# A change to a kernel

A Trainium2 kernel in raw Bass. Each change is traced through the code before it is run; then its result is given, and at the end why.

## The inputs

From the reference program:

~~~python
kernel_name = 'mk_gnn_preln_d2_gnn_r8_118a41'
~~~

The reference program's inputs, by name, type and shape:

~~~text
x: float32 [12500, 128]
src: int32 [200000]
dst: int32 [200000]
edge_attr_50: float32 [200000, 50]
L0_gnn_W_rel: float32 [128, 128]
L0_gnn_W_root: float32 [128, 128]
L0_gnn_b_rel: float32 [128]
L1_gnn_We1: float32 [50, 128]
L1_gnn_be1: float32 [128]
L1_gnn_We2: float32 [128, 128]
L1_gnn_be2: float32 [128]
L1_gnn_Wn1: float32 [128, 128]
L1_gnn_bn1: float32 [128]
L1_gnn_Wn2: float32 [128, 128]
L1_gnn_bn2: float32 [128]
~~~

## The kernel

This version passes the check below.

~~~python
from contextlib import ExitStack
import concourse.bass as bass
from concourse import mybir
F32 = mybir.dt.float32
I32 = mybir.dt.int32
ALU = mybir.AluOpType
ACT = mybir.ActivationFunctionType
AX = mybir.AxisListType
P = 128
N_NODES = 12500
N_EDGES = 200000
D = 128
D_EDGE = 50
EPS = 1e-5
TB = 4
BLOCK = TB * P
N_BLOCKS = -(-N_EDGES // BLOCK)
U = 17
ITERS = N_BLOCKS // U
assert ITERS * U == N_BLOCKS
GROUPS = -(-N_NODES // BLOCK)
N_PAD = GROUPS * BLOCK
BLOCKS_PAD = 512
BASE_MAX = N_PAD - P
HALF = 9
GB = 3
G = -(-U // GB)
N_SUMS = ITERS * G
assert G % 2 == 0 and HALF % GB == 0 and U == (G - 1) * GB + 2
H_SETS = 5
assert GROUPS % H_SETS == 0
H_BY_ACT = (3, 4)
LATE = GROUPS - (ITERS - 1)
LATE_STEPS = -(-GROUPS // LATE)
assert LATE > 0 and BASE_MAX > N_NODES and LATE * LATE_STEPS - GROUPS < LATE
def build(nc, x, src_cols, dst_cols, dst_blocks, ef_blocks, w_rel_t, w_root_t, b_rel, we1, be1, we2, be2,
          wn1, bn1, wn2, bn2, out):
    h_rows = nc.dram_tensor("h_rows", (N_PAD, D), F32, kind="Internal").ap()
    h1_rows = nc.dram_tensor("h1_rows", (N_PAD, D), F32, kind="Internal").ap()
    y_rows = nc.dram_tensor("y_rows", (N_PAD, D), F32, kind="Internal").ap()
    lo_dram = nc.dram_tensor("lo_dram", (P, BLOCKS_PAD // P), I32, kind="Internal").ap()
    hi_dram = nc.dram_tensor("hi_dram", (P, BLOCKS_PAD // P), I32, kind="Internal").ap()
    def node_group(rows, g):
        return rows.rearrange("(g t p) f -> g p t f", t=TB, p=P)[bass.ds(g, 1)].rearrange("g p t f -> p (g t) f")
    with ExitStack() as ctx:
        def sb(name, shape, dt=F32):
            return ctx.enter_context(nc.sbuf_tensor(name, shape, dt))
        def bank(name):
            return ctx.enter_context(nc.psum_tensor(name, [P, TB * P], F32))
        def sem(name):
            return ctx.enter_context(nc.semaphore(name))
        agg = [sb("agg0", [P, N_PAD]), sb("agg1", [P, N_PAD])]
        rows = sb("rows", [P, U, TB, D])
        onehot = sb("onehot", [P, 2, GB * TB, P])
        idx = sb("idx", [P, U * TB], I32)
        dst_sb = sb("dst_sb", [P, N_BLOCKS, TB], I32)
        dst_rel = sb("dst_rel", [P, N_BLOCKS + GB, TB])
        blk_sb = agg[1][:, 0:BLOCKS_PAD // P * BLOCK].bitcast(I32).rearrange("p (c e) -> p c e", e=BLOCK)
        lo_sb = sb("lo_sb", [P, BLOCKS_PAD // P], I32)
        hi_sb = sb("hi_sb", [P, BLOCKS_PAD // P], I32)
        base_all = sb("base_all", [P, BLOCKS_PAD], I32)
        hi_row = sb("hi_row", [1, BLOCKS_PAD], I32)
        sum_base = sb("sum_base", [P, N_SUMS], I32)
        sum_hi = sb("sum_hi", [1, N_SUMS], I32)
        base_row = sb("base_row", [1, N_SUMS], I32)
        diff_row = sb("diff_row", [1, N_SUMS], I32)
        due_row = sb("due_row", [1, N_SUMS], I32)
        span = sb("span", [1, 2], I32)
        plan = sb("plan", [1, 2], I32)
        iota_i = sb("iota_i", [P, P], I32)
        part_i = sb("part_i", [P, 1], I32)
        iota_f = sb("iota_f", [P, P])
        part_f = sb("part_f", [P, 1])
        ident = sb("ident", [P, P])
        eps = sb("eps", [P, 1])
        w_rel_sb, w_root_sb = sb("w_rel_sb", [D, D]), sb("w_root_sb", [D, D])
        we1_sb, we2_sb = sb("we1_sb", [D_EDGE, D]), sb("we2_sb", [D, D])
        wn1_sb, wn2_sb = sb("wn1_sb", [D, D]), sb("wn2_sb", [D, D])
        be1_col, be2_col, bn1_col = sb("be1_col", [D, 1]), sb("be2_col", [D, 1]), sb("bn1_col", [D, 1])
        b_rel_all, bn2_all = sb("b_rel_all", [P, D]), sb("bn2_all", [P, D])
        e_stats, e_mv = sb("e_stats", [P, U, TB, 6]), sb("e_mv", [P, U, TB, 2])
        e_std, e_rstd, e_shift = sb("e_std", [P, U, TB]), sb("e_rstd", [P, U, TB]), sb("e_shift", [P, U, TB])
        n_stats, n_mv = sb("n_stats", [P, LATE, TB, 6]), sb("n_mv", [P, LATE, TB, 2])
        n_std, n_rstd = sb("n_std", [P, LATE, TB]), sb("n_rstd", [P, LATE, TB])
        n_shift = sb("n_shift", [P, LATE, TB])
        xs, ys = sb("xs", [P, LATE, TB, D]), sb("ys", [P, LATE, TB, D])
        def node_sets(name, k):
            return [sb(name, [P, TB, D])[:, :, :]] + [rows[:, (LATE - 1) * k + r, :, :] for r in range(LATE - 1)]
        def flat(sets):
            return [s.rearrange("p t f -> p (t f)") for s in sets]
        node_work = sb("node_work", [P, 3, BLOCK])
        def work_sets(k):
            return [node_work[:, k, :].rearrange("p (t f) -> p t f", t=TB),
                    *(rows[:, (LATE - 1) * k + r, :, :] for r in range(LATE - 1))]
        hs, h1s = work_sets(0)[0], work_sets(1)
        hT, aggT = flat(node_sets("hT", 3)), flat(work_sets(2))
        ef = [sb("ef_a", [D_EDGE, GB, BLOCK])[:, :, :], node_work[0:D_EDGE, :, :]]
        hidden = sb("hidden", [P, 2, BLOCK])
        iota_ps = bank("iota_ps")
        seg_ps = bank("seg")
        hid_ps = [bank("hid_a"), bank("hid_b"), bank("hid_c")]
        ew_ps = [bank("ew_a"), bank("ew_b")]
        node = bank("node")
        seg = [[seg_ps, ew_ps[0]], [seg_ps, seg_ps]]
        node_t, node_o = [node, hid_ps[0], ew_ps[0]], [node, hid_ps[1], ew_ps[1]]
        weights = agg[0][:, 0:2 * BLOCK].rearrange("p (b e) -> p b e", e=BLOCK)
        h_table = agg[1]
        h_x = [xs[:, 0, :, :], xs[:, 1, :, :], xs[:, 2, :, :], hs, h1s[0]]
        h_out = [ys[:, 0, :, :], ys[:, 1, :, :], ys[:, 2, :, :],
                 *(s.rearrange("p (t f) -> p t f", t=TB) for s in (hT[0], aggT[0]))]
        h_turn = [*hid_ps, *ew_ps]
        assert LATE <= 3
        s_idx_a, s_idx_b = sem("s_idx_a"), sem("s_idx_b")
        s_dst, s_blk, s_lo_out, s_hi_out = sem("s_dst"), sem("s_blk"), sem("s_lo_out"), sem("s_hi_out")
        s_lohi, s_lohi_back = sem("s_lohi"), sem("s_lohi_back")
        s_wts = sem("s_wts")
        s_iota, s_const, s_setup, s_plan = sem("s_iota"), sem("s_const"), sem("s_setup"), sem("s_plan")
        s_ident, s_pass = sem("s_ident"), sem("s_pass")
        s_rows = [[sem(f"s_rows{l}_{g}") for g in range(G)] for l in range(2)]
        s_seg = [sem("s_seg_done0"), sem("s_seg_done1")]
        s_acc = [sem("s_acc_done0"), sem("s_acc_done1")]
        s_onehot = sem("s_onehot")
        s_bn, s_recip = sem("s_bn"), sem("s_recip")
        s_stats, s_std, s_shift, s_h = sem("s_stats"), sem("s_std"), sem("s_shift"), sem("s_h")
        s_ef = [sem("s_ef_a"), sem("s_ef_b")]
        s_hid, s_silu, s_ew, s_msg = sem("s_hid_done"), sem("s_silu"), sem("s_ew_done"), sem("s_msg")
        s_ew_t, s_weights = sem("s_ew_turned"), sem("s_weights")
        s_nx, s_nT, s_nbias = sem("s_nx"), sem("s_nT"), sem("s_nbias")
        s_nx1 = sem("s_nx1")
        s_nbn, s_nstats, s_nstd, s_nrecip = sem("s_nbn"), sem("s_nstats"), sem("s_nstd"), sem("s_nrecip")
        s_nshift = sem("s_nshift")
        s_no, s_nh1, s_ny, s_h1_out, s_y_out = sem("s_no"), sem("s_nh1"), sem("s_ny"), sem("s_h1_out"), sem("s_y_out")
        s_my, s_mhid, s_msilu, s_mo, s_mbias = sem("s_my"), sem("s_mhid"), sem("s_msilu"), sem("s_mo"), sem("s_mbias")
        s_mout, s_out = sem("s_mout"), sem("s_out")
        s_hx = [sem(f"s_hx{r}") for r in range(H_SETS)]
        s_hbn, s_hstats, s_hstd, s_hrecip = sem("s_hbn"), sem("s_hstats"), sem("s_hstd"), sem("s_hrecip")
        s_hshift, s_hh, s_hturn = sem("s_hshift"), sem("s_hh"), sem("s_hturn")
        s_hcopy = [sem(f"s_hcopy{r}") for r in range(H_SETS)]
        s_hstore = [sem(f"s_hstore{r}") for r in range(H_SETS)]
        block = ctx.enter_context(nc.Block())
        N_WTS = 11
        def blocks_of(g):
            return range(g * GB, min((g + 1) * GB, U))
        def landed(i, g):
            share = 16 * TB * len(blocks_of(g))
            return i * share + share
        def summed(i, g):
            return i * G + (G + g + 1)
        def hold(eng, s, value):
            eng.wait_ge(s, value)
            eng.nop(nofuse=True)
        def load_plan(eng):
            eng.wait_ge(s_plan, 1)
            passes = eng.value_load(plan[0:1, 0:1], min_val=1, max_val=-(-N_PAD // P) + 1)
            n_late = eng.value_load(plan[0:1, 1:2], min_val=1, max_val=LATE_STEPS)
            return passes, n_late
        def loop_group(it):
            return (it + (GROUPS - 1)) % GROUPS
        def late_groups(j):
            return [(j * LATE + (GROUPS - LATE + r)) % GROUPS for r in range(LATE)]
        def side_by_side(updates):
            for u in sorted(updates[0]):
                for steps in updates:
                    steps[u]()
        def updates(layer, passes, n_late):
            return passes * (ITERS - 1 + layer) + n_late * LATE
        @block.sync
        def _(sp):
            def load_idx(it, first, last, s):
                sp.dma_start(idx[:, first * TB:last * TB],
                             src_cols[:, bass.ds(it * (U * TB) + first * TB, (last - first) * TB)]).then_inc(s, 16)
            load_idx(0, 0, HALF, s_idx_a)
            load_idx(0, HALF, U, s_idx_b)
            sp.dma_start(blk_sb[:, :, :], dst_blocks.rearrange("p (c e) -> p c e", e=BLOCK)).then_inc(s_blk, 16)
            def load_h(k, r):
                sp.dma_start(h_x[r], node_group(x, k * H_SETS + r)).then_inc(s_hx[r], 16)
            def store_h(k, r):
                hold(sp, s_hh, k * H_SETS + (r + 1))
                sp.dma_start(node_group(h_rows, k * H_SETS + r), h_out[r]).then_inc(s_hstore[r], 16)
            for r in range(H_SETS):
                load_h(0, r)
            sp.dma_start(dst_sb[:, :, :], dst_cols.rearrange("p (k t) -> p k t", t=TB)).then_inc(s_dst, 16)
            for dst, w in ((w_rel_sb, w_rel_t), (w_root_sb, w_root_t), (we1_sb, we1), (we2_sb, we2),
                           (wn1_sb, wn1), (wn2_sb, wn2), (be1_col, be1), (be2_col, be2), (bn1_col, bn1)):
                sp.dma_start(dst[:, :], w).then_inc(s_wts, 16)
            for dst, b in ((b_rel_all, b_rel), (bn2_all, bn2)):
                sp.dma_start(dst[:, :], b.to_broadcast([P, D])).then_inc(s_wts, 16)
            sp.wait_ge(s_lohi, 2)
            sp.dma_start(lo_dram, lo_sb[:, :]).then_inc(s_lo_out, 16)
            sp.dma_start(hi_dram, hi_sb[:, :]).then_inc(s_hi_out, 16)
            lo_row = lo_dram.rearrange("p c -> (p c)").rearrange("(a k) -> a k", a=1)
            sp.wait_ge(s_lo_out, 16)
            sp.dma_start(base_all[:, :], lo_row.to_broadcast([P, BLOCKS_PAD])).then_inc(s_lohi_back, 16)
            sp.wait_ge(s_hi_out, 16)
            sp.dma_start(hi_row[:, :], hi_dram.rearrange("p c -> (p c)").rearrange("(a k) -> a k", a=1)
                         ).then_inc(s_lohi_back, 16)
            with sp.Fori(0, GROUPS // H_SETS - 1) as k:
                for r in range(H_SETS):
                    store_h(k, r)
                    load_h(k + 1, r)
            for r in range(H_SETS):
                store_h(GROUPS // H_SETS - 1, r)
            for r in range(H_SETS):
                hold(sp, s_hstore[r], 16 * (GROUPS // H_SETS + 1))
            hold(sp, s_hturn, GROUPS)
            passes, n_late = load_plan(sp)
            def node_x(groups, n):
                hold(sp, s_ny, n + 1)
                for r, g in enumerate(groups):
                    sp.dma_start(xs[:, r, :, :], node_group(x, g)).then_inc(s_nx, 16)
            def next_idx(layer, i, it):
                for g in range(HALF // GB):
                    hold(sp, s_rows[layer][g], landed(i, g))
                load_idx(it + 1, 0, HALF, s_idx_a)
                for g in range(HALF // GB, G):
                    hold(sp, s_rows[layer][g], landed(i, g))
                load_idx(it + 1, HALF, U, s_idx_b)
            with sp.Fori(0, passes) as p:
                next_idx(0, p * ITERS, 0)
                with sp.Fori(1, ITERS) as it:
                    node_x([loop_group(it)], p * (ITERS - 1) + it - 1)
                    next_idx(0, p * ITERS + it, it)
            with sp.Fori(0, n_late) as j:
                node_x(late_groups(j), passes * (ITERS - 1) + j * LATE)
            hold(sp, s_y_out, updates(0, passes, n_late) * 16)
            def node_y(groups, n):
                hold(sp, s_mout, n + 1)
                for r, g in enumerate(groups):
                    sp.dma_start(ys[:, r, :, :], node_group(y_rows, g)).then_inc(s_my, 16)
            with sp.Fori(0, passes) as p:
                with sp.Fori(0, ITERS) as it:
                    i = p * ITERS + it
                    node_y([loop_group(it)], i)
                    next_idx(1, i, it)
            with sp.Fori(0, n_late) as j:
                node_y(late_groups(j), passes * ITERS + j * LATE)
        @block.gpsimd
        def _(pool):
            nc.gpsimd.iota(iota_i[:, :], pattern=[[1, P]], base=0, channel_multiplier=0)
            nc.gpsimd.iota(part_i[:, :], pattern=[[0, 1]], base=0, channel_multiplier=1)
            nc.gpsimd.iota(due_row[:, :], pattern=[[BLOCK, ITERS], [0, G]], base=0,
                           channel_multiplier=0).then_inc(s_iota, 1)
            passes_so_far = pool.alloc_register("passes_so_far")
            pool.reg_mov(passes_so_far, 1)
            def gather(layer, table, i, loads):
                for g in range(G):
                    if g == 0:
                        hold(pool, s_idx_a, loads * 16 + 16)
                    if g == HALF // GB:
                        hold(pool, s_idx_b, loads * 16 + 16)
                    hold(pool, s_seg[layer], i * G + (g + 1))
                    for u in blocks_of(g):
                        for t in range(TB):
                            j = u * TB + t
                            pool.indirect_dma_start(
                                out=rows[:, u, t, :], out_offset=None, in_=table,
                                in_offset=bass.IndirectOffsetOnAxis(ap=idx[:, j:j + 1], axis=0),
                            ).then_inc(s_rows[layer][g], 16)
            with pool.Fori(0, passes_so_far) as p:
                gather(0, x, p * ITERS, p * ITERS)
                for r in range(H_SETS):
                    hold(pool, s_hstore[r], 16 * (GROUPS // H_SETS + 1))
                with pool.Fori(1, ITERS) as it:
                    i = p * ITERS + it
                    gather(0, h_rows, i, i)
                hold(pool, s_plan, 1)
                pool.reg_load(passes_so_far, plan[0:1, 0:1])
            passes, n_late = load_plan(pool)
            hold(pool, s_h1_out, updates(0, passes, n_late) * 16)
            hold(pool, s_ny, updates(0, passes, n_late) + 1)
            with pool.Fori(0, passes) as p:
                with pool.Fori(0, ITERS) as it:
                    i = p * ITERS + it
                    gather(1, h1_rows, i, passes * ITERS + i)
        @block.tensor
        def _(pe):
            pe.sem_inc(s_seg[0], G)
            pe.sem_inc(s_seg[1], G)
            pe.sem_inc(s_weights, 1)
            for r in range(H_SETS):
                pe.sem_inc(s_hstore[r], 16)
                pe.sem_inc(s_hcopy[r], 1)
            pe.wait_ge(s_ident, 1)
            with pe.Fori(0, GROUPS // H_SETS) as k:
                for r in range(H_SETS):
                    n = k * H_SETS + r
                    pe.wait_ge(s_hcopy[r], k + 1)
                    pe.wait_ge(s_hh, n + 1)
                    for t in range(TB):
                        tr = pe.transpose(h_turn[r][:, t * P:(t + 1) * P], h_out[r][:, t, :], ident[:, :])
                    tr.then_inc(s_hturn, 1)
            for r in range(H_SETS):
                hold(pe, s_hcopy[r], GROUPS // H_SETS + 1)
            passes, n_late = load_plan(pe)
            pe.wait_ge(s_wts, 16 * N_WTS)
            def segment_sum(layer, i, u):
                g, k = u // GB, u % GB
                if layer == 1 and k == 0:
                    pe.wait_ge(s_acc[1], i * G + (g + 1))
                last = u == blocks_of(g)[-1]
                for t in range(TB):
                    mm = pe.matmul(seg[layer][g % 2][:, 0:P], rows[:, u, t, :], onehot[:, g % 2, k * TB + t, :],
                                   start=(k == 0 and t == 0), stop=(last and t == TB - 1))
                if last:
                    mm.then_inc(s_seg[layer], 1)
            def node_update0(n, r):
                def product():
                    pe.wait_ge(s_nT, n + 1)
                    for t in range(TB):
                        o = node_o[r][:, t * D:(t + 1) * D]
                        pe.matmul(o, hT[r][:, t * P:(t + 1) * P], w_root_sb[:, :], start=True, stop=False)
                        mm = pe.matmul(o, aggT[r][:, t * P:(t + 1) * P], w_rel_sb[:, :], start=False, stop=True)
                    mm.then_inc(s_no, 1)
                return {1: product}
            with pe.Fori(0, passes) as p:
                for g in range(G):
                    pe.wait_ge(s_onehot, p * (N_SUMS + 1) + (g + 1))
                    for u in blocks_of(g):
                        pe.wait_ge(s_h, p * U + (u + 1))
                        segment_sum(0, p * ITERS, u)
                with pe.Fori(1, ITERS) as it:
                    i = p * ITERS + it
                    steps = node_update0(p * (ITERS - 1) + it - 1, 0)
                    for g in range(G):
                        if g in steps:
                            steps[g]()
                        pe.wait_ge(s_onehot, i * G + p + (g + 1))
                        pe.wait_ge(s_rows[0][g], landed(i, g))
                        for u in blocks_of(g):
                            segment_sum(0, i, u)
            hold(pe, s_acc[0], passes * N_SUMS + 1)
            with pe.Fori(0, n_late) as j:
                side_by_side([node_update0(passes * (ITERS - 1) + j * LATE + r, r) for r in range(LATE)])
            def edge_hidden(i, u, freed):
                g, k = u // GB, u % GB
                if freed is not None:
                    hold(pe, s_weights, freed + 1)
                if k == 0:
                    pe.wait_ge(s_ef[g % 2], i * (8 * G) + 16 * (g // 2 + 1))
                pe.matmul(hid_ps[u % 3][:, :], we1_sb[:, :], ef[g % 2][:, k, :], start=True, stop=True
                          ).then_inc(s_hid, 1)
            def edge_weights(i, u):
                pe.wait_ge(s_silu, i * U + (u + 1))
                pe.matmul(hid_ps[u % 3][:, :], we2_sb[:, :], hidden[:, u % 2, :], start=True, stop=True
                          ).then_inc(s_ew_t, 1)
            def edge_turned(i, u):
                pe.wait_ge(s_weights, i * U + (u + 2))
                for t in range(TB):
                    tr = pe.transpose(ew_ps[u % 2][:, t * P:(t + 1) * P], weights[:, u % 2, t * P:(t + 1) * P],
                                      ident[:, :])
                tr.then_inc(s_ew, 1)
            def node_update1(g, n, r, acc_done):
                def hidden_layer():
                    hold(pe, s_mout, n - r + 1)
                    hold(pe, s_acc[1], acc_done)
                    pe.matmul(node_t[r][:, :], wn1_sb[:, :], agg[1][:, bass.ds(g * BLOCK, BLOCK)],
                              start=True, stop=True).then_inc(s_mhid, 1)
                def product():
                    pe.wait_ge(s_msilu, n + 1)
                    for t in range(TB):
                        mm = pe.matmul(node_o[r][:, t * D:(t + 1) * D], hT[r][:, t * P:(t + 1) * P], wn2_sb[:, :],
                                       start=True, stop=True)
                    mm.then_inc(s_mo, 1)
                return {4: hidden_layer, 7: product}
            edge_hidden(0, 0, None)
            edge_hidden(0, 1, None)
            edge_weights(0, 0)
            with pe.Fori(0, passes) as p:
                with pe.Fori(0, ITERS) as it:
                    i = p * ITERS + it
                    steps = node_update1(loop_group(it), i, 0, i * G + 1)
                    def summed_block(u):
                        pe.wait_ge(s_msg, i * U + (u + 1))
                        segment_sum(1, i, u)
                    for u in range(U):
                        if u in steps:
                            steps[u]()
                        if u + 2 < U:
                            edge_hidden(i, u + 2, i * U + u)
                            edge_weights(i, u + 1)
                            edge_turned(i, u)
                        elif u + 1 < U:
                            edge_weights(i, u + 1)
                            edge_hidden(i + 1, 0, i * U + (u + 1))
                            edge_turned(i, u)
                        else:
                            edge_hidden(i + 1, 1, i * U + (u + 1))
                            edge_turned(i, u)
                            edge_weights(i + 1, 0)
                        if u > 0:
                            summed_block(u - 1)
                    summed_block(U - 1)
            hold(pe, s_weights, passes * ITERS * U + 2)
            hold(pe, s_silu, passes * ITERS * U + 2)
            with pe.Fori(0, n_late) as j:
                side_by_side([node_update1(g, passes * ITERS + j * LATE + r, r, passes * N_SUMS + 1)
                              for r, g in enumerate(late_groups(j))])
        @block.scalar
        def _(act):
            act.wait_ge(s_const, 1)
            with act.Fori(0, GROUPS // H_SETS) as k:
                def std_h(r):
                    act.wait_ge(s_hstats, k * H_SETS + (r + 1))
                    nc.scalar.activation(e_std[:, r, :], e_mv[:, r, :, 1], ACT.Sqrt,
                                         bias=eps[:, :]).then_inc(s_hstd, 1)
                def relu_h(r):
                    act.wait_ge(s_hshift, k * H_SETS + (r + 1))
                    act.wait_ge(s_hcopy[r], k + 1)
                    act.wait_ge(s_hstore[r], k * 16 + 16)
                    for t in range(TB):
                        op = nc.scalar.activation(h_out[r][:, t, :], h_x[r][:, t, :], ACT.Relu,
                                                  bias=e_shift[:, r, t:t + 1], scale=e_rstd[:, r, t:t + 1])
                    op.then_inc(s_hh, 1)
                std_h(0)
                for r in range(H_SETS):
                    if r + 1 < H_SETS:
                        std_h(r + 1)
                    relu_h(r)
                for r in H_BY_ACT:
                    act.wait_ge(s_hturn, k * H_SETS + (r + 1))
                    nc.scalar.activation(h_table[:, bass.ds(k * (H_SETS * BLOCK) + r * BLOCK, BLOCK)],
                                         h_turn[r][:, :], ACT.Copy).then_inc(s_hcopy[r], 1)
            passes, n_late = load_plan(act)
            act.wait_ge(s_wts, 16 * N_WTS)
            for r in range(H_SETS):
                hold(act, s_hcopy[r], GROUPS // H_SETS + 1)
            for r in range(H_SETS):
                hold(act, s_hstore[r], 16 * (GROUPS // H_SETS + 1))
            def edge_std(n, u):
                act.wait_ge(s_stats, n + (u + 1))
                nc.scalar.activation(e_std[:, u, :], e_mv[:, u, :, 1], ACT.Sqrt, bias=eps[:, :]).then_inc(s_std, 1)
            def edge_relu(n, u):
                act.wait_ge(s_shift, n + (u + 1))
                for t in range(TB):
                    op = nc.scalar.activation(rows[:, u, t, :], rows[:, u, t, :], ACT.Relu,
                                              bias=e_shift[:, u, t:t + 1], scale=e_rstd[:, u, t:t + 1])
                op.then_inc(s_h, 1)
            def node_std(n, r):
                act.wait_ge(s_nstats, n + 1)
                nc.scalar.activation(n_std[:, r, :], n_mv[:, r, :, 1], ACT.Sqrt, bias=eps[:, :]).then_inc(s_nstd, 1)
            def node_relu(dst, n, r):
                act.wait_ge(s_nshift, n + 1)
                for t in range(TB):
                    op = nc.scalar.activation(dst[:, t, :], xs[:, r, t, :], ACT.Relu,
                                              bias=n_shift[:, r, t:t + 1], scale=n_rstd[:, r, t:t + 1])
                op.then_inc(s_nh1, 1)
            def node_update0(g, n, r, acc_done, issued):
                def turned():
                    nc.scalar.activation(hT[r], h_table[:, bass.ds(g * BLOCK, BLOCK)], ACT.Copy)
                    act.wait_ge(s_acc[0], acc_done)
                    nc.scalar.activation(aggT[r], agg[0][:, bass.ds(g * BLOCK, BLOCK)],
                                         ACT.Copy).then_inc(s_nT, 1)
                def h1():
                    node_relu(h1s[r], n, r)
                    act.wait_ge(s_nh1, n + 1)
                    act.dma_start(node_group(h1_rows, g), h1s[r]).then_inc(s_h1_out, 16)
                def y():
                    act.wait_ge(s_ny, n + 2)
                    act.dma_start(node_group(y_rows, g), ys[:, r, :, :]).then_inc(s_y_out, 16)
                def stored():
                    act.wait_ge(s_h1_out, issued * 16)
                    act.wait_ge(s_y_out, issued * 16)
                return {0: turned, 1: lambda: node_std(n, r), 2: h1, 3: y, 4: stored}
            with act.Fori(0, passes) as p:
                edge_std(p * U, 0)
                for u in range(U):
                    edge_relu(p * U, u)
                    if u + 1 < U:
                        edge_std(p * U, u + 1)
                with act.Fori(1, ITERS) as it:
                    n = p * (ITERS - 1) + it - 1
                    side_by_side([node_update0(loop_group(it), n, 0, (p * ITERS + it) * G + 1, n + 1)])
            hold(act, s_acc[0], passes * N_SUMS + 1)
            with act.Fori(0, n_late) as j:
                n = passes * (ITERS - 1) + j * LATE
                side_by_side([node_update0(g, n + r, r, passes * N_SUMS + 1, n + LATE)
                              for r, g in enumerate(late_groups(j))])
            def node_update1(g, n, r, issued):
                def hidden_layer():
                    act.wait_ge(s_mhid, n + 1)
                    nc.scalar.activation(hT[r], node_t[r][:, :], ACT.Silu, bias=bn1_col[:, :]).then_inc(s_msilu, 1)
                def result():
                    act.wait_ge(s_mout, n + 2)
                    act.dma_start(node_group(out, g), xs[:, r, :, :]).then_inc(s_out, 16)
                def stored():
                    act.wait_ge(s_out, issued * 16)
                return {5: hidden_layer, 11: result, 15: stored}
            def load_ef(it, g):
                first, blocks = g * GB, len(blocks_of(g))
                act.dma_start(ef[g % 2][:, 0:blocks, :],
                              ef_blocks[bass.ds(it * U + first, blocks)].rearrange("k c e -> c k e")
                              ).then_inc(s_ef[g % 2], 16)
            def edge_silu(i, u):
                act.wait_ge(s_hid, i * U + (u + 1))
                nc.scalar.activation(hidden[:, u % 2, :], hid_ps[u % 3][:, :], ACT.Silu,
                                     bias=be1_col[:, :]).then_inc(s_silu, 1)
            def edge_weights(i, u):
                act.wait_ge(s_ew_t, i * U + (u + 1))
                nc.scalar.activation(weights[:, u % 2, :], hid_ps[u % 3][:, :], ACT.Identity,
                                     bias=be2_col[:, :]).then_inc(s_weights, 1)
            load_ef(0, 0)
            load_ef(0, 1)
            edge_silu(0, 0)
            with act.Fori(0, passes) as p:
                with act.Fori(0, ITERS) as it:
                    i = p * ITERS + it
                    steps = node_update1(loop_group(it), i, 0, i + 1)
                    for u in range(U):
                        g = u // GB
                        if u == blocks_of(g)[-1]:
                            load_ef(it + (g + 2) // G, (g + 2) % G)
                        if u + 1 < U:
                            edge_silu(i, u + 1)
                        else:
                            edge_silu(i + 1, 0)
                        edge_weights(i, u)
                        if u in steps:
                            steps[u]()
            edge_silu(passes * ITERS, 1)
            edge_weights(passes * ITERS, 0)
            hold(act, s_ew, passes * ITERS * U)
            for b in range(2):
                hold(act, s_ef[b], passes * (8 * G * ITERS) + 16)
            with act.Fori(0, n_late) as j:
                n = passes * ITERS + j * LATE
                side_by_side([node_update1(g, n + r, r, n + LATE) for r, g in enumerate(late_groups(j))])
        @block.vector
        def _(dve):
            v = nc.vector
            dve.sem_inc(s_acc[0], 1)
            dve.sem_inc(s_acc[1], 1)
            dve.sem_inc(s_ny, 1)
            dve.sem_inc(s_mout, 1)
            v.memset(eps[:, :], EPS).then_inc(s_const, 1)
            dve.wait_ge(s_iota, 1)
            v.tensor_copy(iota_ps[:, 0:P], iota_i[:, :])
            v.tensor_copy(iota_f[:, :], iota_i[:, :])
            v.tensor_copy(part_f[:, :], part_i[:, :]).then_inc(s_setup, 1)
            dve.wait_ge(s_setup, 1)
            v.tensor_scalar(ident[:, :], iota_f[:, :], part_f[:, 0:1], None, ALU.is_equal).then_inc(s_ident, 1)
            dve.wait_ge(s_blk, 16)
            v.tensor_reduce(lo_sb[:, :], blk_sb[:, :, :], AX.X, ALU.min).then_inc(s_lohi, 1)
            v.tensor_reduce(hi_sb[:, :], blk_sb[:, :, :], AX.X, ALU.max).then_inc(s_lohi, 1)
            def stats_of(src, u, s_part, part, s_all):
                for t in range(TB):
                    op = v.bn_stats(e_stats[:, u, t, :], src[:, t, :])
                op.then_inc(s_part, 1)
                hold(dve, s_part, part)
                for t in range(TB):
                    op = v.bn_aggr(e_mv[:, u, t, :], e_stats[:, u, t, :])
                op.then_inc(s_all, 1)
            def shift_of(u, s_root, s_inverse, s_done, count):
                dve.wait_ge(s_root, count)
                v.reciprocal(e_rstd[:, u, :], e_std[:, u, :]).then_inc(s_inverse, 1)
                dve.wait_ge(s_inverse, count)
                v.scalar_tensor_tensor(e_shift[:, u, :], e_mv[:, u, :, 0], -1.0, e_rstd[:, u, :],
                                       ALU.mult, ALU.mult).then_inc(s_done, 1)
            with dve.Fori(0, GROUPS // H_SETS) as k:
                def stats_h(r):
                    dve.wait_ge(s_hx[r], k * 16 + 16)
                    stats_of(h_x[r], r, s_hbn, k * H_SETS + (r + 1), s_hstats)
                def copy_h(r):
                    dve.wait_ge(s_hturn, k * H_SETS + (r + 1))
                    v.tensor_copy(h_table[:, bass.ds(k * (H_SETS * BLOCK) + r * BLOCK, BLOCK)],
                                  h_turn[r][:, :]).then_inc(s_hcopy[r], 1)
                stats_h(0)
                for r in range(H_SETS):
                    if r + 1 < H_SETS:
                        stats_h(r + 1)
                    shift_of(r, s_hstd, s_hrecip, s_hshift, k * H_SETS + (r + 1))
                    if r >= 2:
                        copy_h(r - 2)
            v.memset(agg[0][:, :], 0.0)
            dve.wait_ge(s_lohi_back, 32)
            def reduce_sums(dst, per_block, op):
                by_iter = per_block[:, 0:N_BLOCKS].rearrange("p (i u) -> p i u", u=U)
                out = dst[:, :].rearrange("p (i g) -> p i g", g=G)
                full = (G - 1) * GB
                v.tensor_reduce(out[:, :, 0:G - 1], by_iter[:, :, 0:full].rearrange("p i (g k) -> p i g k", k=GB),
                                AX.X, op)
                return v.tensor_reduce(out[:, :, G - 1], by_iter[:, :, full:U], AX.X, op)
            reduce_sums(sum_base, base_all, ALU.min).then_inc(s_setup, 1)
            reduce_sums(sum_hi, hi_row, ALU.max).then_inc(s_setup, 1)
            dve.wait_ge(s_setup, 3)
            v.tensor_copy(base_row[:, :], sum_base[0:1, :])
            v.tensor_tensor(diff_row[:, :], sum_hi[:, :], sum_base[0:1, :], ALU.subtract).then_inc(s_setup, 1)
            dve.wait_ge(s_setup, 4)
            v.tensor_reduce(span[:, 0:1], diff_row[:, :], AX.X, ALU.max).then_inc(s_setup, 1)
            dve.wait_ge(s_setup, 5)
            v.tensor_tensor(diff_row[:, :], sum_base[0:1, :], due_row[:, :], ALU.subtract).then_inc(s_setup, 1)
            v.tensor_scalar(plan[:, 0:1], span[:, 0:1], 7, None, ALU.arith_shift_right).then_inc(s_setup, 1)
            dve.wait_ge(s_setup, 7)
            v.tensor_reduce(span[:, 1:2], diff_row[:, :], AX.X, ALU.min).then_inc(s_setup, 1)
            dve.wait_ge(s_setup, 8)
            v.tensor_scalar(plan[:, 0:1], plan[:, 0:1], 1.0, None, ALU.add).then_inc(s_setup, 1)
            v.tensor_scalar(span[:, 1:2], span[:, 1:2], 0.0, 1.0 - LATE_STEPS, ALU.is_ge, ALU.mult).then_inc(s_setup, 1)
            dve.wait_ge(s_setup, 10)
            v.tensor_scalar(plan[:, 1:2], span[:, 1:2], float(LATE_STEPS), None, ALU.add).then_inc(s_plan, 1)
            passes, n_late = load_plan(dve)
            dve.wait_ge(s_dst, 16)
            def window_targets():
                full = (G - 1) * GB * TB
                dst = dst_sb[:, :, :].rearrange("p (i u) t -> p i (u t)", u=U)
                rel = dst_rel[:, 0:N_BLOCKS, :].rearrange("p (i u) t -> p i (u t)", u=U)
                base = sum_base[:, :].rearrange("p (i g) -> p i g", g=G)
                v.tensor_tensor(rel[:, :, 0:full].rearrange("p i (g e) -> p i g e", g=G - 1),
                                dst[:, :, 0:full].rearrange("p i (g e) -> p i g e", g=G - 1),
                                base[:, :, 0:G - 1].unsqueeze(3).to_broadcast([P, ITERS, G - 1, GB * TB]),
                                ALU.subtract)
                return v.tensor_tensor(rel[:, :, full:U * TB], dst[:, :, full:U * TB],
                                       base[:, :, G - 1:G].to_broadcast([P, ITERS, U * TB - full]), ALU.subtract)
            def next_pass(n):
                v.tensor_scalar(dst_rel[:, :, :], dst_rel[:, :, :], float(P), None, ALU.subtract)
                v.tensor_scalar(base_row[:, :], base_row[:, :], float(P), float(BASE_MAX), ALU.add,
                                ALU.min).then_inc(s_pass, 1)
                dve.wait_ge(s_pass, n)
            def one_hot(it, g):
                tiles = len(blocks_of(g)) * TB
                return v.tensor_tensor(
                    onehot[:, g % 2, 0:tiles, :],
                    iota_ps[:, 0:P].unsqueeze(1).to_broadcast([P, tiles, P]),
                    dst_rel[:, bass.ds(it * U + g * GB, tiles // TB), :].rearrange("p k t -> p (k t)").unsqueeze(2)
                    .to_broadcast([P, tiles, P]),
                    ALU.is_equal)
            def add_window(layer, i, it, g):
                base = dve.value_load(base_row[0:1, bass.ds(it * G + g, 1)], min_val=0, max_val=BASE_MAX)
                window = agg[layer][:, bass.ds(base, P)]
                dve.wait_ge(s_acc[layer], i * G + (g + 1))
                dve.wait_ge(s_seg[layer], summed(i, g))
                v.tensor_tensor(window, seg[layer][g % 2][:, 0:P], window, ALU.add).then_inc(s_acc[layer], 1)
            def edge_stats(p, u):
                if u % GB == 0:
                    dve.wait_ge(s_rows[0][u // GB], landed(p * ITERS, u // GB))
                stats_of(rows[:, u, :, :], u, s_bn, p * U + (u + 1), s_stats)
            def edge_shift(p, u):
                shift_of(u, s_std, s_recip, s_shift, p * U + (u + 1))
            def node_stats(n, r):
                for t in range(TB):
                    op = v.bn_stats(n_stats[:, r, t, :], xs[:, r, t, :])
                op.then_inc(s_nbn, 1)
                hold(dve, s_nbn, n + 1)
                for t in range(TB):
                    op = v.bn_aggr(n_mv[:, r, t, :], n_stats[:, r, t, :])
                op.then_inc(s_nstats, 1)
            def node_shift(n, r):
                dve.wait_ge(s_nstd, n + 1)
                v.reciprocal(n_rstd[:, r, :], n_std[:, r, :]).then_inc(s_nrecip, 1)
                dve.wait_ge(s_nrecip, n + 1)
                v.scalar_tensor_tensor(n_shift[:, r, :], n_mv[:, r, :, 0], -1.0, n_rstd[:, r, :],
                                       ALU.mult, ALU.mult).then_inc(s_nshift, 1)
            def node_update0(n, r, loaded):
                def x1():
                    dve.wait_ge(s_no, n + 1)
                    o = node_o[r][:, :].rearrange("p (t f) -> p t f", t=TB)
                    v.tensor_tensor(o, o, b_rel_all[:, :].unsqueeze(1).to_broadcast([P, TB, D]),
                                    ALU.add).then_inc(s_nbias, 1)
                    dve.wait_ge(s_nbias, n + 1)
                    dve.wait_ge(s_nx, loaded * 16)
                    v.tensor_tensor(xs[:, r, :, :], o, xs[:, r, :, :], ALU.add).then_inc(s_nx1, 1)
                    dve.wait_ge(s_nx1, n + 1)
                    node_stats(n, r)
                def y():
                    dve.wait_ge(s_nh1, n + 1)
                    v.tensor_tensor(ys[:, r, :, :], xs[:, r, :, :], h1s[r], ALU.add).then_inc(s_ny, 1)
                return {3: x1, 4: lambda: node_shift(n, r), 5: y}
            v.memset(dst_rel[:, N_BLOCKS:N_BLOCKS + GB, :], 0.0)
            window_targets().then_inc(s_setup, 1)
            dve.wait_ge(s_setup, 11)
            hold(dve, s_hh, GROUPS)
            for r in range(H_SETS):
                hold(dve, s_hcopy[r], GROUPS // H_SETS + 1)
            with dve.Fori(0, passes) as p:
                one_hot(0, 0).then_inc(s_onehot, 1)
                edge_stats(p, 0)
                edge_stats(p, 1)
                edge_shift(p, 0)
                for u in range(U):
                    g = u // GB
                    if u + 2 < U:
                        edge_stats(p, u + 2)
                    if u + 1 < U:
                        edge_shift(p, u + 1)
                    if u == blocks_of(g)[-1]:
                        if g > 0:
                            add_window(0, p * ITERS, 0, g - 1)
                        one_hot((g + 1) // G, (g + 1) % G).then_inc(s_onehot, 1)
                with dve.Fori(1, ITERS) as it:
                    i = p * ITERS + it
                    n = p * (ITERS - 1) + it - 1
                    steps = node_update0(n, 0, n + 1)
                    for g in range(G):
                        if g > 0:
                            add_window(0, i, it, g - 1)
                        else:
                            add_window(0, i - 1, it - 1, G - 1)
                        one_hot(it + (g + 1) // G, (g + 1) % G).then_inc(s_onehot, 1)
                        if g in steps:
                            steps[g]()
                add_window(0, p * ITERS + (ITERS - 1), ITERS - 1, G - 1)
                dve.wait_ge(s_acc[0], p * N_SUMS + (N_SUMS + 1))
                next_pass(p + 1)
            with dve.Fori(0, n_late) as j:
                n = passes * (ITERS - 1) + j * LATE
                side_by_side([node_update0(n + r, r, n + LATE) for r in range(LATE)])
            hold(dve, s_nT, updates(0, passes, n_late))
            v.memset(agg[1][:, :], 0.0)
            window_targets()
            v.tensor_copy(base_row[:, :], sum_base[0:1, :]).then_inc(s_setup, 1)
            dve.wait_ge(s_setup, 12)
            def message(i, u):
                dve.wait_ge(s_ew, i * U + (u + 1))
                if u % GB == 0:
                    dve.wait_ge(s_rows[1][u // GB], landed(i, u // GB))
                ew = ew_ps[u % 2][:, :].rearrange("p (t f) -> p t f", t=TB)
                v.tensor_tensor(rows[:, u, :, :], ew, rows[:, u, :, :], ALU.mult).then_inc(s_msg, 1)
            def node_update1(n, r, loaded):
                def result():
                    dve.wait_ge(s_mo, n + 1)
                    o = node_o[r][:, :].rearrange("p (t f) -> p t f", t=TB)
                    v.tensor_tensor(o, o, bn2_all[:, :].unsqueeze(1).to_broadcast([P, TB, D]),
                                    ALU.add).then_inc(s_mbias, 1)
                    dve.wait_ge(s_mbias, n + 1)
                    dve.wait_ge(s_my, loaded * 16)
                    v.tensor_tensor(xs[:, r, :, :], o, ys[:, r, :, :], ALU.add).then_inc(s_mout, 1)
                return {10: result}
            def edge_blocks(i, it, first):
                steps = node_update1(i, 0, i + 1)
                for u in range(U):
                    g, k = u // GB, u % GB
                    message(i, u)
                    if k == 0:
                        if g > 0:
                            add_window(1, i, it, g - 1)
                        elif not first:
                            add_window(1, i - 1, it - 1, G - 1)
                    if k == 1:
                        one_hot(it + (g + 1) // G, (g + 1) % G)
                    if u in steps:
                        steps[u]()
            with dve.Fori(0, passes) as p:
                one_hot(0, 0)
                edge_blocks(p * ITERS, 0, True)
                with dve.Fori(1, ITERS) as it:
                    edge_blocks(p * ITERS + it, it, False)
                add_window(1, p * ITERS + (ITERS - 1), ITERS - 1, G - 1)
                dve.wait_ge(s_acc[1], p * N_SUMS + (N_SUMS + 1))
                next_pass(passes + p + 1)
            with dve.Fori(0, n_late) as j:
                n = passes * ITERS + j * LATE
                side_by_side([node_update1(n + r, r, n + LATE) for r in range(LATE)])
def kernel(x, src, dst, edge_attr_50, L0_gnn_W_rel, L0_gnn_W_root, L0_gnn_b_rel, L1_gnn_We1, L1_gnn_be1,
           L1_gnn_We2, L1_gnn_be2, L1_gnn_Wn1, L1_gnn_bn1, L1_gnn_Wn2, L1_gnn_bn2):
    import numpy as np
    import concourse.bacc as bacc
    from concourse.bass_utils import run_bass_kernel_spmd as run
    edges_pad = N_BLOCKS * BLOCK
    x_pad = np.zeros((N_PAD, D), np.float32)
    x_pad[:N_NODES] = x
    src_pad = np.zeros(edges_pad, np.int32)
    src_pad[:N_EDGES] = src
    dst_pad = np.full(BLOCKS_PAD * BLOCK, N_NODES, np.int32)
    dst_pad[:N_EDGES] = dst
    ef_pad = np.zeros((edges_pad, D_EDGE), np.float32)
    ef_pad[:N_EDGES] = edge_attr_50
    src_cols = src_pad.reshape(-1, P).T
    ef_cols = ef_pad.reshape(N_BLOCKS, BLOCK, D_EDGE).transpose(0, 2, 1)
    arrays = {
        "x": x_pad,
        "src_cols": np.concatenate([src_cols, src_cols[:, :U * TB]], axis=1),
        "dst_cols": dst_pad[:edges_pad].reshape(-1, P).T,
        "dst_blocks": dst_pad.reshape(P, -1),
        "ef_blocks": np.concatenate([ef_cols, ef_cols[:2 * GB]]),
        "w_rel_t": np.asarray(L0_gnn_W_rel).T, "w_root_t": np.asarray(L0_gnn_W_root).T,
        "b_rel": np.asarray(L0_gnn_b_rel)[None, :],
        "we1": L1_gnn_We1, "be1": np.asarray(L1_gnn_be1)[:, None],
        "we2": L1_gnn_We2, "be2": np.asarray(L1_gnn_be2)[:, None],
        "wn1": L1_gnn_Wn1, "bn1": np.asarray(L1_gnn_bn1)[:, None],
        "wn2": L1_gnn_Wn2, "bn2": np.asarray(L1_gnn_bn2)[None, :],
    }
    arrays = {name: np.ascontiguousarray(a) for name, a in arrays.items()}
    nc = bacc.Bacc("TRN2", target_bir_lowering=False, num_devices=1)
    args = [nc.dram_tensor(name, a.shape, mybir.dt.from_np(a.dtype), kind="ExternalInput").ap()
            for name, a in arrays.items()]
    out = nc.dram_tensor("out", (N_PAD, D), F32, kind="ExternalOutput").ap()
    build(nc, *args, out)
    got = run(nc, [arrays], core_ids=[0])
    return got.results[0]["out"][:N_NODES]
~~~

## The check

Each version is built for the chip and then run in the instruction-level simulator with its race detector on. The run must end, and the outputs must be finite and agree with the reference within bounds. A version can fail by a data race, a semaphore race, a deadlock, NaN or inf, wrong values, a read of memory that it has not written, or a refusal by the build. The simulator fills memory that was never written with NaN and refuses most reads of bytes that still belong to an earlier tile. The race detector takes semaphore waits and drains, with what follows from them, as order. Queue order serves between TensorE's matmuls and transposes, except in the row-tile case below; on another engine it does not order a compute instruction's write after an earlier compute instruction's read, whatever the distance. It also counts as data races, when nothing orders them, two engines on one PSUM bank and 32-partition quadrant, reads included; two matmuls from different row tiles of one tiling mode into one bank and quadrant; and two Pool instructions in which different Q7 cores both read or both write the same 16 partitions, the cores being counted from each operand's start partition. A wait on an engine's compute instruction covers its earlier compute instructions. Most reads of SBUF or PSUM bytes last written under another tensor's name are refused, padding included.

## Change 1, to the kernel above

~~~diff
--- before.py
+++ after.py
@@ -144,6 +144,9 @@
         def landed(i, g):
             share = 16 * TB * len(blocks_of(g))
             return i * share + share
+        def all_but_one_landed(i, u):
+            g = u // GB
+            return i * (16 * TB * len(blocks_of(g))) + 16 * (TB * (u - g * GB + 1) - 1)
         def summed(i, g):
             return i * G + (G + g + 1)
         def hold(eng, s, value):
@@ -256,6 +259,7 @@
                                 out=rows[:, u, t, :], out_offset=None, in_=table,
                                 in_offset=bass.IndirectOffsetOnAxis(ap=idx[:, j:j + 1], axis=0),
                             ).then_inc(s_rows[layer][g], 16)
+                        hold(pool, s_rows[layer][g], all_but_one_landed(i, u))
             with pool.Fori(0, passes_so_far) as p:
                 gather(0, x, p * ITERS, p * ITERS)
                 for r in range(H_SETS):
~~~

### Trace

1. Inventory.
- Hunk 1 adds the helper `all_but_one_landed(i, u)`. It is pure arithmetic on `i`, `GB`, `TB` and `blocks_of(g)`, and touches no memory.
- Hunk 2 adds `hold(pool, s_rows[layer][g], all_but_one_landed(i, u))` after the four gathers of each block `u`, for both layers. It touches the semaphores `s_rows[0][0..5]` and `s_rows[1][0..5]`. No buffer, bank, shape or index changes.

2. Counts, first trip. With layer 0, i=0, g=0, `blocks_of(0)` is 0,1,2 and the share is 16·4·3 = 192. Block 0 gives 16·(4·1−1) = 48 with 4 gathers issued (64 at most). Block 1 gives 16·7 = 112 with 8 issued (128). Block 2 gives 16·11 = 176 with 12 issued (192). For g=5, blocks 15 and 16, the share is 128: block 15 gives 48 and block 16 gives 112.

3. Middle and last trips. With i=1, g=0 the base is 192, so the thresholds are 240, 304 and 368 against 256, 320 and 384 issued. At it=22 (ITERS = 391/17 = 23), g=5, the base is 22·128 = 2816, so the thresholds are 2864 and 2928 against 2880 and 2944. Layer 1 uses its own semaphores and starts from `i = p * ITERS + it` = 0, so the bases agree there too.

4. Can the new wait block for ever? Every threshold is 16 below what Pool has itself issued before the wait, and a gather once issued waits on no semaphore. `idx` is held by `s_idx_a` or `s_idx_b`, and `rows` by `s_seg`, before the issue. Pool therefore always resumes. Next, `next_idx` on sync waits for `landed(i, g)`, which Pool still reaches, since the last gather of each group is issued before the group's last hold. No cycle forms.

5. Legality. `hold` issues `wait_ge` and `nop(nofuse=True)`, and Pool already uses it with register expressions such as `i * G + (g + 1)`. In the new expression `len(blocks_of(g))` and `u - g * GB` are Python integers, and only `i` is a register expression. There is no operand in memory, so nothing new can be unwritten or out of bounds.

6. Does the wait alter what protects `rows`? PE, DVE and sync still wait for the full `landed(i, g)`: 192, 384 and so on. No reader is moved to the partial value, and Pool issues no access that relies on which gathers landed. Data ordering is unchanged, so neither a data race nor wrong values comes from a consumer.

7. Which increments satisfy the wait for 48? The writers are four `indirect_dma_start(...).then_inc(s_rows[layer][g], 16)` calls, t=0..3, with no wait between them. All four may be in flight together. The Trainium skill's DMA page says that the up to sixteen engines finish independently, that nothing orders DMAs across them, and that two DMAs in flight on one semaphore can fill each other's count. So 48 can be reached by t=0,1,2 complete, or by t=0,1,3, or by parts of all four.

8. Does the single SWDGE queue close that? The same page says placing both on the same queue does not order completion; only the full count is a statement about landed data. Three gathers' worth of count is not "the first three". One queue is therefore no order among these increments.

9. Does any line put the fourth gather's increment on one side of the wait? No. That gather is issued before the wait and nothing waits for it until 64 is passed. Block 1's hold at 112 has the same shape: of 8 gathers, any 7 suffice, and block 0's straggler may land before or after either wait. The unchanged waits differ. `landed(0, 0)` = 192 needs all twelve gathers, and the next trip's gathers on that semaphore wait for `s_seg`, whose PE increments follow full landing of the group. The full waits are thus met by one fixed set of increments, and the new ones are not.

10. Other places. The nop after each hold delays Pool only. Setup iotas, `passes_so_far` and `plan` are untouched. In layer 1 the same partial waits appear, but layer 0, block 0 is met first.

11. Weighing. No deadlock, no illegal operand and no changed data order are expected. The fault is the first new wait, `s_rows[0][0]` at 48 with 64 outstanding, which different completion increments can meet, though no data depends on it. It occurs at the first block on every run. The remaining doubt is whether the detector treats one software queue's gathers as completing in order. The forecast is a semaphore race.

Verdict before the run: it fails with a semaphore race (chance of passing: 15 in 100).

### Result

The version failed with a semaphore race.

~~~text
SemaphoreRace: Pool (I-506) waits for semaphore $115 s_rows0_0 >= 48, which can be met by Pool (I-491) (incremented it to 16), Pool (I-494) (incremented it to 32), Pool (I-497) (incremented it to 48) and also by Pool (I-494) (incremented it to 32), Pool (I-497) (incremented it to 48), Pool (I-500) (incremented it to 64): on hardware the wait may pass after either.
~~~

## Trying a fix

Steps 7 and 9 found it: the wait is the hold of 48 on `s_rows0_0`; I-491, I-494, I-497 and I-500 are the four gathers of block 0. The repair must hold before each block's last gather, which leaves that increment ordered after the wait, everywhere.

~~~diff
--- before.py
+++ after.py
@@ -256,9 +256,10 @@
                         for t in range(TB):
                             j = u * TB + t
+                            if t == TB - 1:
+                                hold(pool, s_rows[layer][g], all_but_one_landed(i, u))
                             pool.indirect_dma_start(
                                 out=rows[:, u, t, :], out_offset=None, in_=table,
                                 in_offset=bass.IndirectOffsetOnAxis(ap=idx[:, j:j + 1], axis=0),
                             ).then_inc(s_rows[layer][g], 16)
-                        hold(pool, s_rows[layer][g], all_but_one_landed(i, u))
             with pool.Fori(0, passes_so_far) as p:
                 gather(0, x, p * ITERS, p * ITERS)
~~~

At the holds 48, 112 and 176 exactly 3, 7 and 11 gathers of the trip are issued, so each wait needs every increment outstanding; later trips add a base already landed through `s_seg`. Each threshold equals what Pool has issued, so no deadlock arises. Group 5 and layer 1 agree. The full `landed` waits are unchanged. The small remaining risk is a second fault hidden behind the first. Chance of passing: 93 in 100.

The patched version passed the check.

The run confirms that the holds no longer draw the semaphore race; the patched version was not run on a chip. The patch cures the fault: at each hold the threshold equals all that Pool has issued on that semaphore. It gives up the overlap of a block's last gather with that block's first three, but still enters the next block of a group with at most one of the group's gathers outstanding.

## Why change 1 failed

A wait is sound when each increment that it does not count is ordered after the wait, or after the increments that it counts. The Trainium skill's DMA page supplies the ground: engines finish independently. Before the change the full `landed(i, g)` waits and the `s_seg` hold kept to this.

On a chip the partial wait likely harms nothing (not run): PE, DVE and sync still wait for the full `landed(i, g)`.

The trace in hindsight. The forecast was right, and for the cause reported. Step 7 decided it, by asking which increments can make up the threshold, and step 8 refused to take one queue as completion order. The arithmetic of steps 2 and 3 agrees with the code, and step 9's contrast with the full waits holds. The result settles step 11's doubt: the detector does not treat the gathers of Pool's queue as completing in order. The patched version kept the thresholds of steps 2 and 3 and moved only the place of the hold, and it passed.

To carry over. When a wait is added on a semaphore, compare its threshold with every increment that can reach the semaphore. Where the wait counts DMA increments, each increment that the threshold leaves out must be ordered after the wait, or after the increments that the wait counts. Sharing one queue does not order the increments of DMAs on one semaphore.
